# A change to a kernel

A Trainium2 kernel in raw Bass. Each change is traced through the code before it is run; then its result is given, and at the end why.

## The inputs

The reference program's inputs, by name, type and shape:

~~~text
x: float32 [4, 512, 512]
ctx_512: float32 [4, 1601, 128]
L0_attn_wq: float32 [512, 512]
L0_attn_wk: float32 [512, 256]
L0_attn_wv: float32 [512, 256]
L0_attn_wo: float32 [512, 512]
L0_xattn_Wq: float32 [512, 512]
L0_xattn_Wkv_expand: float32 [1024, 128]
L0_xattn_Wout: float32 [512, 512]
L0_ffn_weight1: bfloat16 [1408, 512]
L0_ffn_weight2: bfloat16 [1408, 512]
L0_ffn_weight3: bfloat16 [512, 1408]
~~~

## The kernel

This version passes the check below. Parts that the changes do not touch are left out, as marked.

~~~python
from contextlib import ExitStack
import concourse.bass as bass
from concourse import mybir
F32, F32R, BF16, I32 = mybir.dt.float32, mybir.dt.float32r, mybir.dt.bfloat16, mybir.dt.int32
ALU = mybir.AluOpType
ACT = mybir.ActivationFunctionType
AX = mybir.AxisListType
P = 128
B, S, D = 4, 512, 512
NH, HD = 16, 32
NP = NH // 2
KT = D // P
TT = S // P
L = 128
FF = 1408
FT = FF // P
SCALE = float(HD) ** -0.5
# ... lines 18 to 25 left out
class Chain:
    def __init__(self, eng, sem, base=0):
        self.eng, self.sem, self.base, self.n = eng, sem, base, 0
# ... lines 29 to 32 left out
    def need(self, n=None):
        self.eng.wait_ge(self.sem, self.base + (self.n if n is None else n))
def nf4_stage(nc, w_nat, wq_dram, w_self, xt_dram, wh, wl, xin, xh, xl):
    W, NB, E = 3, FF * D // 64, FF * D // P
# ... lines 37 to 40 left out
    GW = W * E // NG
    GB, GK = GW // 512, GW // 64
    NT = len(NF4_UPTO)
    RING = 5
    HT = GW // P // 2
    MAGIC = 12582912.0
    assert NT % RING == 0 and NG % 2 == 1 and W * E % NG == 0
    flat = nc.dram_tensor("nf4_scalers", (W, NB), BF16).ap()
    flatq = nc.dram_tensor("nf4_scalers_q", (W, NB), BF16).ap()
    ctx = ExitStack()
    with ctx:
        def sb(name, shape, dt):
            return ctx.enter_context(nc.sbuf_tensor(f"nf4_{name}", shape, dt))
        def sem(name):
            return ctx.enter_context(nc.semaphore(f"nf4_{name}"))
        nat = sb("nat", [P, W * E], BF16)
        scal = sb("scal", [P, W * C], BF16)
        rec = sb("rec", [P, W * C], F32)
        dqn = sb("dqn", [P, W * C], BF16)
        tot = sb("tot", [P, W], F32)
        onesq = sb("ones", [P, P], F32)
        ident = sb("ident", [P, P], BF16)
        mean = sb("mean", [P, W], BF16)
        meanf = sb("meanf", [P, W], F32)
        sc = sb("sc", [SB, W, SPB, 64], BF16)
        cen = sb("cen", [SB, W, SPB, 64], BF16)
        amax = sb("amax", [SB, W, SPB], BF16)
        ramax = sb("ramax", [SB, W, SPB], F32)
        qf = sb("qf", [SB, W, SPB], BF16)
        rqf = sb("rqf", [SB, W, SPB], F32)
        qs = sb("qs", [SB, W, SPB, 64], BF16)
        qr = sb("qr", [SB, W, SPB, 64], F32)
        dq = sb("dq", [SB, W, SPB, 64], BF16)
# ... lines 74 to 77 left out
        ws = sb("w_self", [P, KT, wh.shape[2]], F32)
        acc = ctx.enter_context(nc.psum_tensor("nf4_acc", [P, 2, GB * 512], F32))
        tp = ctx.enter_context(nc.psum_tensor("nf4_tp", [P, 2, 512], F32))
        nat_in = [sem(f"nat_in{w}") for w in range(W)]
# ... lines 82 to 85 left out
        ws_in, hi_ok, lo_ok = sem("w_self_in"), sem("w_hi_ok"), sem("w_lo_ok")
# ... lines 87 to 104 left out
        def blocks(t, g):
            at = g * GK
            v = t[:, at:at + GK] if isinstance(g, int) else t[:, bass.ds(at, GK)]
            return v[:, :, None].broadcast_to([P, GK, 64])
        @block.sync
        def _(sp):
            for w in range(W):
                sp.dma_start(nat[:, E * w:E * w + E], w_nat[w]).then_inc(nat_in[w], 16)
            for w in range(W):
                sp.wait_ge(scal_ok, w + 1)
                sp.dma_start(flat_rows(flat, w), by_row(scal, w)).then_inc(flat_out, 16)
            sp.wait_ge(flat_out, 16 * W)
# ... lines 117 to 119 left out
            sp.wait_ge(dq_ok, W)
            sp.dma_start(flatq.rearrange("w (p s k) -> p w s k", p=SB, s=SPB), dq[:, :, :, :]).then_inc(flatq_out, 16)
            sp.wait_ge(flatq_out, 16)
            for w in range(W):
# ... lines 124 to 126 left out
            def stage(g, parity, before):
                sp.wait_ge(tp_free, g * 2 + 4)
                at = g * GW
                sp.dma_start(wq_dram[:, at:at + GW] if isinstance(g, int) else wq_dram[:, bass.ds(at, GW)],
# ... lines 131 to 136 left out
        def _(pool):
# ... lines 138 to 143 left out
            def divide(g, parity):
                at = g * GW
                v = nat[:, at:at + GW] if isinstance(g, int) else nat[:, bass.ds(at, GW)]
# ... lines 147 to 151 left out
            for kt in range(KT):
                pool.wait_ge(hi_ok, kt + 1)
                pool.tensor_tensor(wl[:, kt, :], ws[:, kt, :], wh[:, kt, :].bitcast(F32), ALU.subtract).then_inc(lo_ok, 1)
            pool.wait_ge(lo_ok, KT)
# ... lines 156 to 166 left out
        def _(pe):
            pe.wait_ge(const_ok, 2)
            pe.wait_ge(tot_ok, 1)
            nc.tensor.matmul(tp[:, 0, 0:W], onesq[:, :], tot[:, :], start=True, stop=True).then_inc(sum_ok, 1)
            pe.sem_inc(step_used, RING)
            pe.sem_inc(tp_full, 4)
            def transposes(g, parity):
                pe.wait_ge(round_ok, g + 3)
                for h in range(2):
                    pe.wait_ge(tp_free, g * 2 + (h + 1))
                    for j in range(HT):
                        at = P * (HT * h + j)
                        last = nc.tensor.transpose(tp[:, h, :].bitcast(BF16)[:, P * j:P * j + P],
                                                   wr[:, parity, at:at + P], ident[:, :])
                    last.then_inc(tp_full, 1)
            def stage(g, parity, before, first=False):
                for k in range(NT):
# ... lines 184 to 186 left out
                    for b in range(GB):
                        at = slice(512 * b, 512 * b + 512)
                        last = nc.tensor.matmul(acc[:, parity, at], ident[:, :], steps[:, k % RING, at],
                                                start=k == 0, stop=k == NT - 1)
                    last.then_inc(step_used, 1)
# ... lines 192 to 197 left out
        def _(act):
# ... lines 199 to 206 left out
            for kt in range(KT):
# ... lines 208 to 213 left out
        def _(dve):
            V = nc.vector
            ch = Chain(dve, seq)
            for w in range(W):
                dve.wait_ge(nat_in[w], 16)
                V.tensor_reduce(scal[:, cols(w)], nat[:, E * w:E * w + E].rearrange("p (c k) -> p c k", k=64),
                                AX.X, ALU.max, apply_absolute_value=True).then_inc(scal_ok, 1)
            dve.wait_ge(scal_ok, W)
            V.reduce_sum(tot[:, :], scal[:, :].rearrange("p (w c) -> p w c", w=W), AX.X).then_inc(tot_ok, 1)
            V.reciprocal(rec[:, :], scal[:, :]).then_inc(rec_ok, 1)
            def round_trip(g, parity):
                dve.wait_ge(dqn_in, 16 * W)
# ... lines 226 to 241 left out
            ch.tick(V.tensor_scalar(mean[:, :], tp[:, 0, 0:W], 1.0 / NB, None, ALU.mult))
# ... lines 243 to 246 left out
            for w in range(W):
                ch.tick(V.tensor_scalar(cen[:, w], sc[:, w], meanf[0:SB, w:w + 1], None, ALU.subtract))
            ch.need()
            ch.tick(V.tensor_reduce(amax[:, :, :], cen[:, :, :, :], AX.X, ALU.max, apply_absolute_value=True))
# ... lines 251 to 256 left out
            for w in range(W):
# ... lines 258 to 263 left out
            for w in range(W):
                ch.tick(V.tensor_tensor(dq[:, w], qr[:, w], rqf[:, w, :, None].broadcast_to([SB, SPB, 64]), ALU.mult))
            ch.need()
            for w in range(W):
# ... lines 268 to 272 left out
def attention_stage(nc, tag, cross, weights, x_dram, xt_dram, ctx_dram, rope_dram, out_dram):
    NQ = KT
    NK = 4 if cross else 2
    DV = 512 if cross else 256
    WW = 1024 if cross else 1536
    NS = 5 if cross else 4
    LEAD = 2
    SLOTS = 4
    KS = 2 if cross else 1
    STK = 16 * (6 + 3 * KS)
    PW = 1536 if cross else 2048
    VU = DV * TT // 1024
# ... lines 285 to 289 left out
        wv_at, wo_at = (lambda kt: (kt, 768)), (lambda g: (g, 1024))
    KC = 1 if cross else KT
    NEXT = {2: ["x0", "x1"], 3: ["q0"], 4: ["k0"], 5: ["k1"], 6: ["q1"]} if cross else \
        {2: ["q0"], 3: ["k0"], 4: ["q1"]}
    RAW = [what for p in sorted(NEXT) for what in NEXT[p]]
    VALUES = [f"v{u}" for u in range(VU)]
# ... lines 296 to 308 stand in the diff
            return m * ST_PER + (ST_PRO + (ST_BATCH if more else ST_LAST).index(what) + 1)
        if isinstance(m, int) and m == 0:
# ... lines 311 to 323 stand in the diff
    with ctx:
        def sb(name, shape, dt):
            return ctx.enter_context(nc.sbuf_tensor(f"{tag}_{name}", shape, dt))
        def sem(name):
            return ctx.enter_context(nc.semaphore(f"{tag}_{name}"))
        if cross:
            wh = sb("w_hi", [P, NS, WW], F32R)
            wl = sb("w_lo", [P, NS, WW], F32R)
            xh = sb("x_hi", [P, KT, S], F32R)
            xl = sb("x_lo", [P, KT, S], F32R)
# ... lines 334 to 345 left out
            rtab = sb("rope_tab", [P, 2, S], F32)
        qh = sb("q_hi", [P, NQ, S], F32R)
        ql = sb("q_lo", [P, NQ, S], F32R)
        kh = sb("k_hi", [P, NK, S], F32R)
        kl = sb("k_lo", [P, NK, S], F32R)
        vv = sb("v", [P, TT, DV], F32)
# ... lines 352 to 358 stand in the diff
        pvr = sb("pv_raw", [P, 2, S], F32)
        sumT = sb("sum_T", [P, S], F32)
        rcp = sb("rcp", [P, 16], F32)
        rcpT = sb("rcp_T", [P, S], F32)
        oh = sb("o_hi", [P, NQ, S], F32R)
        ol = sb("o_lo", [P, NQ, S], F32R)
# ... lines 365 to 370 left out
        ones = sb("ones", [P, HD], F32)
        sco = ctx.enter_context(nc.psum_tensor(f"{tag}_scores", [P, 2, 512], F32))
        stt = ctx.enter_context(nc.psum_tensor(f"{tag}_scores_T", [P, 2, 1024], F32))
        pv = ctx.enter_context(nc.psum_tensor(f"{tag}_pv", [P, 2, 512], F32))
        w_in = [sem(f"w_in{s}") for s in range(KT + 2)] if cross else []
        w_hi_ok, w_lo_ok = sem("w_hi_ok"), sem("w_lo_ok")
# ... lines 377 to 379 left out
        c_in, c_split = sem("c_in"), sem("c_split")
        cut = sem("cut")
        swapped, turned, summed = sem("swapped"), sem("raw_cos"), sem("rope_sum")
        hi_ok, o_hi = sem("raw_hi_ok"), sem("o_hi_ok")
        stk = [sem(f"stack_in{s}") for s in range(SLOTS)]
        mro = [sem(f"mrow_in{s}") for s in range(SLOTS)]
# ... lines 386 to 392 stand in the diff
        CONSTS = 5 if cross else 3
        block = ctx.enter_context(nc.Block())
        def loop(eng, body):
            with eng.Fori(0, B - 1) as n:
                body(n, True)
            body(B - 1, False)
# ... lines 399 to 407 stand in the diff
            for i in range(PARTS):
                if i == PARTS - 1:
                    sp.wait_ge(w_in[i - 1], 16)
                sp.dma_start(part_buffer(i), weight_part(weights.rearrange("s p c -> p s c"), i)).then_inc(w_in[i], 16)
            if not cross:
                sp.dma_start(rtab[:, :, :], rope_dram).then_inc(tab_in, 16)
            def load_stacks(m, p, free=None):
                s = p % SLOTS
                tiles = ("q0" if p < 4 else "q1", "k1" if cross and p >= 4 else "k0")
                count = cut_count(m, max(tiles, key=RAW.index))
                if free is not None:
                    sp.wait_ge(st_full, free)
                    sp.sem_inc(slots_free, 1)
                for lo in range(2):
                    if lo:
                        sp.wait_ge(cut, count)
                    elif cross:
                        sp.wait_ge(st_free, st_count(m, max(tiles, key=RAW.index)))
                    else:
                        sp.wait_ge(hi_ok, count)
                    for r in range(2):
                        at = 64 * (p % 2) + HD * r
                        for row, src in ((64, ql),) if lo else ((0, qh), (32, qh)):
                            sp.dma_start(qst[row:row + HD, s, r, :].bitcast(F32),
                                         src[at:at + HD, p // 2, :].bitcast(F32)).then_inc(stk[s], 16)
                    for r in range(KS):
                        at, g = (64 * (p % 2) + HD * r, p // 2) if cross else (HD * (p % 4), p // 4)
                        for row, src in ((32, kl),) if lo else ((0, kh), (64, kh)):
                            sp.dma_start(kst[row:row + HD, s, r, :].bitcast(F32),
                                         src[at:at + HD, g, :].bitcast(F32)).then_inc(stk[s], 16)
            def step(m, p, more):
                if p + SLOTS < NP or more:
                    load_stacks(*((m, p + SLOTS) if p + SLOTS < NP else (m + 1, p + SLOTS - NP)),
                                st_count(m, ("exp", p, 1, 1), more))
# ... lines 442 to 446 left out
            for p in range(SLOTS):
                load_stacks(0, p)
            for p in EARLY:
                step(0, p, True)
            sp.sem_inc(y_out, 32)
            def body(n, more):
                for p in LATE:
                    step(n, p, more)
                if more:
                    for p in EARLY:
                        step(n + 1, p, True)
                store(n)
            loop(sp, body)
            sp.wait_ge(y_out, 32 * B + 32)
        @block.gpsimd
        def _(pool):
# ... lines 463 to 467 left out
            def load_context(m, free=None):
                if free is not None:
# ... lines 470 to 506 left out
            def rotate(m, what):
# ... lines 508 to 511 left out
                pool.wait_ge(st_free, st_count(m, what))
# ... lines 513 to 520 left out
            def lo_of_o(m, g):
                pool.wait_ge(o_hi, m * NQ + (g + 1))
# ... lines 523 to 532 left out
                pool.dma_start(y[:, :, :], x_dram[n].rearrange("(t p) d -> p t d", p=P)).then_inc(res_in, 16)
            def body(n, more):
                if more and cross:
                    load_x(n + 1)
                    load_context(n + 1, (c_split, n + 1))
                if more and not cross:
                    load_turned(n + 1)
# ... lines 540 to 545 stand in the diff
                        lo_of_o(n, p // 2 - 1)
                    if more and not cross:
                        for what in NEXT.get(p, []):
                            rotate(n + 1, what)
                lo_of_o(n, NQ - 1)
            loop(pool, body)
        @block.tensor
        def _(pe):
            T = nc.tensor
            def body(n, more, first=False):
                sc_base = 0 if first else SC_PRO
                st_base = 0 if first else ST_PRO
                nsc, nst = [0], [0]
                def sc_bank():
                    i = nsc[0]
                    nsc[0] += 1
                    if not first or i >= 2:
                        pe.wait_ge(sc_free, n * SC_PER + (sc_base + i - 1))
                    return sco[:, (sc_base + i) % 2, :]
                def st_bank():
                    i = nst[0]
                    nst[0] += 1
                    if not first or i >= 2:
                        pe.wait_ge(st_free, n * ST_PER + (st_base + i - 1))
                    return stt[:, (st_base + i) % 2, :]
                def products(out, a_hi, a_lo, b_hi, b_lo, start, stop):
                    T.matmul(out, a_hi, b_hi, start=start, stop=False)
                    T.matmul(out, a_hi, b_lo, start=False, stop=False)
                    return T.matmul(out, a_lo, b_hi, start=False, stop=stop)
                def maxima(m, p, units):
                    s = p % SLOTS
                    if 0 in units:
                        pe.wait_ge(stk[s], m * (2 * STK) + STK * (p // SLOTS + 1))
                    for u in units:
                        r, t = u // TT, u % TT
                        width = max(256, P * (t + 1)) if cross else S
                        bank = sc_bank()
                        last = T.matmul(bank[:, 0:width], qst[0:96, s, r, P * t:P * t + P],
                                        kst[0:96, s, r if cross else 0, 0:width], start=True, stop=not cross)
                        if cross:
                            last = T.matmul(bank[:, P * t:P * t + P], ident16[:, :], cmask[:, :], start=False, stop=True)
                        last.then_inc(sc_full, 1)
                def turn_maxima(m, p):
                    bank = sc_bank()
# ... lines 590 to 596 stand in the diff
                    for i in range(2):
                        t = 2 * h + i
                        q0, at = ((0, 0), (128, 512), (256, 0), (256, 256))[t] if cross else (0, 512 * i)
                        last = T.matmul(bank[:, at:at + S - q0], kst[0:98, s, r if cross else 0, P * t:P * t + P],
                                        qst[0:98, s, r, q0:S], start=True, stop=not cross)
                        if cross:
                            at += P if t == 3 else 0
                            last = T.matmul(bank[:, at:at + P], cmask[:, :], ident16[:, :], start=False, stop=True)
# ... lines 605 to 624 stand in the diff
                    for i in range(2):
                        for kt in range(KT):
                            c = 512 * i + P * kt
                            last = T.transpose(bank[:, c:c + P], xin[:, 2 * h + i, P * kt:P * kt + P], ident[:, :])
                    last.then_inc(st_full, 1)
                def project(m, what):
                    g0, of_context = 2 * int(what[1]), cross and what[0] == "k"
                    bank = st_bank()
                    if of_context:
                        pe.wait_ge(c_split, m + 1)
                    elif cross:
# ... lines 636 to 638 left out
                    kc = KC if what[0] == "k" else KT
                    for i in range(2):
                        for kt in range(kc):
                            s, c = (wk_at if what[0] == "k" else wq_at)(kt, g0 + i)
                            a_hi, a_lo = (chi[:, :], clo[:, :]) if of_context else (xh[:, kt, :], xl[:, kt, :])
                            last = products(bank[:, 512 * i:512 * i + 512], wh[:, s, c:c + P], wl[:, s, c:c + P],
                                            a_hi, a_lo, kt == 0, kt == kc - 1)
                    last.then_inc(st_full, 1)
                def project_values(m):
                    if cross:
                        pe.wait_ge(c_split, m + 1)
                    for u in range(VU):
                        bank = st_bank()
                        for i in range(TT // VU):
                            t = (TT // VU) * u + i
                            for kt in range(KC):
# ... lines 655 to 657 left out
                                last = products(bank[:, DV * i:DV * i + DV], a_hi, a_lo, wh[:, s, c:c + DV],
                                                wl[:, s, c:c + DV], kt == 0, kt == KC - 1)
                        last.then_inc(st_full, 1)
                def project_out(m):
                    for t0 in range(0, TT, 2):
                        banks = [sc_bank(), sc_bank()]
                        for gs in (range(NQ - 1), (NQ - 1,)):
                            pe.wait_ge(o_ok, m * NQ + gs[-1] + 1)
                            for i in range(2):
                                c = P * (t0 + i)
                                for g in gs:
                                    s, w0 = wo_at(g)
                                    last = products(banks[i], oh[:, g, c:c + P], ol[:, g, c:c + P], wh[:, s, w0:w0 + D],
                                                    wl[:, s, w0:w0 + D], g == 0, g == NQ - 1)
                                if gs[-1] == NQ - 1:
                                    last.then_inc(sc_full, 1)
                def make(m, what):
                    if what[0] == "x":
                        turn_x(m, int(what[1]))
                    else:
                        project(m, what)
                def step(m, p, ahead):
                    back = (m, p - 1) if p > 0 else None if first else (m - 1, NP - 1)
                    if first and p == 0:
# ... lines 682 to 701 stand in the diff
                if first:
                    pe.wait_ge(const_ok, 1)
                    for what in RAW:
                        if cross and what == "q0":
                            pe.wait_ge(w_hi_ok, PARTS - 1)
                            pe.wait_ge(w_lo_ok, PARTS - 1)
                        make(0, what)
                    pe.wait_ge(const_ok, CONSTS)
                    if cross:
                        pe.wait_ge(w_lo_ok, PARTS)
                    maxima(0, 0, range(8))
                    turn_maxima(0, 0)
                    maxima(0, 1, range(8))
                    for p in EARLY:
                        step(0, p, False if p + LEAD >= NP else True)
                    assert (nsc[0], nst[0]) == (SC_PRO, ST_PRO), (nsc, nst)
                    return
                for p in LATE:
                    step(n, p, more)
                if more:
                    for p in EARLY:
# ... lines 723 to 729 stand in the diff
            loop(pe, body)
        @block.scalar
        def _(act):
            def hi_of_weights(i):
                act.wait_ge(w_in[i], 16)
                nc.scalar.activation(weight_part(wh, i), part_buffer(i), ACT.Copy).then_inc(w_hi_ok, 1)
            for i in range(PARTS - 1):
                hi_of_weights(i)
            def body(n, more, first=False):
                nst = [0]
                def full():
                    i = nst[0]
                    nst[0] += 1
                    act.wait_ge(st_full, n * ST_PER + ((0 if first else ST_PRO) + i + 1))
                    return stt[:, ((0 if first else ST_PRO) + i) % 2, :]
                def evacuate(m, what):
                    bank = full()
                    if what[0] == "x":
                        for i in range(2):
                            t = 2 * int(what[1]) + i
                            nc.scalar.activation(xh[:, :, P * t:P * t + P],
                                                 bank[:, 512 * i:512 * i + 512].rearrange("p (k c) -> p k c", c=P), ACT.Copy)
                    if cross and what[0] != "x":
                        hi, g0 = qh if what[0] == "q" else kh, 2 * int(what[1])
                        if not first:
                            for s in range(SLOTS):
                                act.wait_ge(stk[s], (m - 1) * (2 * STK) + STK * (g0 // 2 + 1))
                        nc.scalar.activation(hi[:, g0:g0 + 2, :], bank.rearrange("p (a c) -> p a c", a=2), ACT.Copy)
# ... lines 758 to 763 left out
                    nc.scalar.activation(raw[:, :], bank, ACT.Copy).then_inc(st_free, 1)
                def values(m):
                    for u in range(VU):
                        bank = full()
                        if u == 0 and not first:
                            act.wait_ge(pv_done, m * NP)
                        k = TT // VU
                        nc.scalar.activation(vv[:, k * u:k * u + k, :].rearrange("p a c -> p (a c)"), bank,
                                             ACT.Copy).then_inc(st_free, 1)
                def load_maxima(m, p):
                    act.wait_ge(sc_free, rows_count(m, p))
                    for part in range(2):
                        act.dma_start(qst[96 + part:97 + part, p % SLOTS].rearrange("o r (t c) -> o (r t) c", c=P).bitcast(F32),
                                      mrow[8 * part:8 * part + 8, p % 2, :].bitcast(F32)).then_inc(mro[p % SLOTS], 16)
# ... lines 778 to 808 stand in the diff
                            evacuate(m + 1, what)
                if first:
                    if not cross:
                        act.sem_inc(x_hi, 2)
                    for what in RAW:
                        evacuate(0, what)
                        if what == "x1":
                            hi_of_weights(PARTS - 1)
                    load_maxima(0, 0)
                    if cross:
                        act.wait_ge(w_lo_ok, PARTS)
                    nc.scalar.activation(pvr[:, 0, 0:HD], ones[:, :], ACT.Copy).then_inc(pv_free, 1)
                    for p in EARLY:
                        step(0, p, True)
                    return
                for p in LATE:
                    step(n, p, more)
                if more:
                    for p in EARLY:
                        step(n + 1, p, True)
                else:
                    copy_weighed(n, NQ - 1)
# ... lines 831 to 833 left out
        def _(dve):
            V = nc.vector
            def body(n, more, first=False, base=0):
                ch = Chain(dve, seq, base)
                nsc = [0]
                def full():
                    i = nsc[0]
                    nsc[0] += 1
                    dve.wait_ge(sc_full, n * SC_PER + ((0 if first else SC_PRO) + i + 1))
                    return sco[:, ((0 if first else SC_PRO) + i) % 2, :]
                def lo_of_weights(i):
                    dve.wait_ge(w_hi_ok, i + 1)
                    V.tensor_tensor(weight_part(wl, i), part_buffer(i), weight_part(wh, i).bitcast(F32),
                                    ALU.subtract).then_inc(w_lo_ok, 1)
# ... lines 848 to 852 left out
                def cut_raw(m, what):
                    dve.wait_ge(st_free, st_count(m, what))
# ... lines 855 to 865 left out
                def swap_waits(m, what):
                    dve.wait_ge(st_free, st_count(m, what))
# ... lines 868 to 872 left out
                def rotate_first(what):
# ... lines 874 to 877 left out
                    dve.wait_ge(st_free, st_count(0, what))
# ... lines 879 to 890 left out
                    V.tensor_copy(hi[:, 2 * int(what[1]):2 * int(what[1]) + 2, :], rsum[:, :, :]).then_inc(hi_ok, 1)
                def hi_of_raw(m, what):
                    g0 = 2 * int(what[1])
                    hi = qh if what[0] == "q" else kh
                    dve.wait_ge(summed, cut_count(m, what))
                    if not first:
# ... lines 897 to 908 stand in the diff
                    hi = mparts[:, p % 2, 0:8]
                    ch.tick(V.tensor_scalar(hi, mx[:, p % 2, :], -1.0, None, ALU.mult))
                    ch.need()
                    V.scalar_tensor_tensor(mparts[:, p % 2, 8:16], mx[:, p % 2, :], -1.0, hi.bitcast(F32),
                                           ALU.mult, ALU.subtract).then_inc(m_ok, 1)
                def rows(m, p):
                    bank = full()
                    if not (isinstance(m, int) and m == 0 and p < 2):
                        q = (p - 2) % NP
                        dve.wait_ge(mro[q % SLOTS], (m if p >= 2 else m - 1) * 64 + 32 * (q // SLOTS + 1))
                    V.tensor_copy(mrow[:, p % 2, :], bank[0:16, 0:P]).then_inc(sc_free, 1)
                def normalise(m, g):
                    dve.wait_ge(pv_free, m * NQ + (g + 2))
# ... lines 922 to 933 left out
                def add_residual(m):
                    dve.wait_ge(res_in, m * 16 + 16)
                    for t in range(TT):
                        bank = full()
                        V.tensor_tensor(y[:, t, :], bank, y[:, t, :], ALU.add).then_inc(sc_free, 1)
                        dve.wait_ge(sc_free, n * SC_PER + (SC_PRO + nsc[0]))
# ... lines 940 to 942 left out
                def layer_norm(ts):
# ... lines 944 to 946 left out
                    for t in ts:
                        last = V.tensor_scalar(y[:, t, :], y[:, t, :], mv[:, t, 0:1], nwt[:, 1, t:t + 1],
                                               ALU.subtract, ALU.mult)
                        if t < ts[-1]:
                            ch.tick(last)
                        else:
                            last.then_inc(ln_ok if t == TT - 1 else ln_half, 1)
                def step(m, p, ahead):
                    turn = (m, p + 1) if p + 1 < NP else (m + 1, 0) if ahead else None
# ... lines 956 to 961 stand in the diff
                        swap(m + 1, what)
# ... lines 963 to 970 stand in the diff
                        cut_raw(m + 1, "x0")
                    if p in (2, 4, 6):
                        normalise(m, p // 2 - 1)
                    if p == 0 and not first:
                        normalise(m - 1, NQ - 1)
                        add_residual(m - 1)
                    if p == 1 and not first:
                        layer_norm(range(TT // 2, TT))
                    if ahead:
                        if cross and p == 3:
                            split_context(m + 1)
                if first:
                    for i in range(PARTS - 1):
                        lo_of_weights(i)
                    if cross:
                        split_context(0)
                    for what in RAW:
                        if cross:
                            cut_raw(0, what)
                            if what == "x1":
# ... lines 991 to 999 stand in the diff
                for p in LATE:
                    step(n, p, more)
                if more:
                    for p in EARLY:
                        step(n + 1, p, True)
                else:
                    normalise(n, NQ - 1)
# ... lines 1007 to 1011 left out
            with dve.Fori(0, B - 1) as n:
                used = body(n, True, base=n * SEQ_PER + start)
                assert used == SEQ_PER, used
            body(B - 1, False, base=(B - 1) * SEQ_PER + start)
# ... lines 1016 to 1036 left out
def ffn_stage(nc, wq_dram, x_dram, out_dram):
    E = FF * KT
    TURN = 4
# ... lines 1040 to 1043 left out
    with ctx:
        def sb(name, shape, dt):
            return ctx.enter_context(nc.sbuf_tensor(f"ffn_{name}", shape, dt))
        def sem(name):
            return ctx.enter_context(nc.semaphore(f"ffn_{name}"))
# ... lines 1049 to 1051 left out
        w3 = sb("w3", [P, FT, KT, P], F32R)
        xin = sb("x_in", [P, TT, D], F32)
        xraw = sb("x_turned", [P, KT, S], F32)
        xh = sb("x_hi", [P, KT, S], F32R)
        xl = sb("x_lo", [P, KT, S], F32R)
# ... lines 1057 to 1068 left out
        py = ctx.enter_context(nc.psum_tensor("ffn_py", [P, TT, 512], F32))
# ... lines 1070 to 1080 left out
        def columns(w, part):
            cut_at = P * KT * FIRST
            return slice(E * w, E * w + cut_at) if part == 0 else slice(E * w + cut_at, E * w + E)
        A_PRO, B_PRO = len(A_TURNS), len(B_TURNS)
# ... lines 1085 to 1088 left out
        def loop(eng, body):
            with eng.Fori(0, B - 1) as n:
                body(n, True)
            body(B - 1, False)
        @block.sync
        def _(sp):
            sp.dma_start(xin[:, :, :], x_dram[0].rearrange("(t p) d -> p t d", p=P)).then_inc(x_in, 16)
            for part in range(2):
                if part == 1:
                    sp.wait_ge(x_in, 16)
                for w in range(2):
                    at = columns(w, part)
                    sp.dma_start(wb[:, at], wq_dram[:, at]).then_inc(w_in[2 * part + w], 16)
# ... lines 1102 to 1115 left out
            sp.wait_ge(y_out, 16 * B + 16)
# ... lines 1117 to 1123 left out
        def _(pe):
            T = nc.tensor
# ... lines 1126 to 1133 left out
            def turn(m, n, first):
                pe.wait_ge(x_in, m * 16 + 16)
                for kt in range(KT):
                    a = kt in A_TURNS
                    at = 0 if first else TURN + 1
                    bank = a_bank(n, at + kt, first) if a else b_bank(n, at + kt - A_PRO, first)
                    for t in range(TT):
                        last = T.transpose(bank[:, P * t:P * t + P], xin[:, t, P * kt:P * kt + P], ident[:, :])
                    last.then_inc(a_full if a else b_full, 1)
            def hidden(w, bank, f, full):
                i = 0
                for kt in range(KT):
                    for x in (xh, xl):
                        last = T.matmul(bank, w[:, P * (KT * f + kt):P * (KT * f + kt) + P], x[:, kt, :],
                                        start=i == 0, stop=i == 2 * KT - 1)
                        i += 1
                last.then_inc(full, 1)
            def contribute(n, f):
# ... lines 1152 to 1155 left out
                for t in range(TT):
                    for i, part in enumerate((hhi, hlo)):
                        last = T.matmul(py[:, t, :], part[:, f % 2, P * t:P * t + P], w3[:, f].rearrange("p t c -> p (t c)"),
                                        start=f == 0 and i == 0, stop=f == FT - 1 and i == 1)
                last.then_inc(y_done, 1)
            pe.wait_ge(const_ok, 1)
            turn(0, 0, True)
            pe.wait_ge(w_ok, 2)
            def body(n, more):
                pe.wait_ge(x_hi_ok, n + 1)
                pe.wait_ge(x_lo_ok, n + 1)
                for f in range(FT):
# ... lines 1168 to 1171 left out
                    if more and f == TURN:
                        turn(n + 1, n, False)
# ... lines 1174 to 1178 left out
        def _(act):
            A = nc.scalar
            def turned(n, at, first):
                for j, kt in enumerate(A_TURNS):
                    act.wait_ge(a_full, n * A_USES + ((0 if first else A_PRO) + at + j + 1))
                    A.activation(xraw[:, kt, :], pa[:, ((0 if first else A_PRO) + at + j) % 2, :],
# ... lines 1185 to 1193 left out
            A.activation(w3[:, :, :, :], wb[:, 2 * E:3 * E].rearrange("p (t f c) -> p f t c", t=KT, f=FT), ACT.Copy).then_inc(w_ok2, 1)
# ... lines 1195 to 1207 left out
        def _(dve):
            V = nc.vector
            def turned(n, at, first):
                dve.wait_ge(b_full, n * B_USES + ((0 if first else B_PRO) + at + 1))
                V.tensor_copy(xraw[:, 3, :], pb[:, ((0 if first else B_PRO) + at) % 2, :]).then_inc(b_free, 1)
# ... lines 1213 to 1217 left out
            for part in range(2):
                for w in range(2):
                    at, to = columns(w, part), columns(0, part)
                    dve.wait_ge(w_in[2 * part + w], 16)
                    V.tensor_copy(wd[w][:, to], wb[:, at]).then_inc(w_ok, 1)
# ... lines 1223 to 1234 left out
            def normalise(ch):
                reciprocal_sqrt(V, ch, mv[:, :, 1], nwt, nwi)
                for t in range(TT):
                    last = V.tensor_scalar(y[:, t, :], y[:, t, :], mv[:, t, 0:1], nwt[:, 1, t:t + 1],
                                           ALU.subtract, ALU.mult)
                    last.then_inc(ln_ok if t == TT - 1 else seq, 1)
# ... lines 1241 to 1273 left out
            with dve.Fori(0, B - 1) as n:
                used = body(n, True, n * SEQ_PER + start)
                assert used == SEQ_PER, used
            body(B - 1, False, (B - 1) * SEQ_PER + start)
def build(nc, x, xt, ctx_t, w_self, w_cross, rope, w_nat, out):
    x1 = nc.dram_tensor("x_after_self", (B, S, D), F32).ap()
    x2 = nc.dram_tensor("x_after_cross", (B, S, D), F32).ap()
    wq = nc.dram_tensor("w_nf4", (P, 3 * FF * KT), BF16).ap()
    with ExitStack() as ctx:
        made = [ctx.enter_context(nc.sbuf_tensor(name, [P, KT, width], dt)) for name, width, dt in (
# ... lines 1284 to 1289 left out
def _rope_tables():
    import numpy as np
    inv = (1.0 / 10000.0 ** (np.arange(0, HD, 2, dtype=np.float32) / np.float32(HD))).astype(np.float32)
    ang = np.arange(S, dtype=np.float32)[:, None] * inv[None, :]
    c, s = np.cos(ang).astype(np.float32).T, np.sin(ang).astype(np.float32).T
    cos, sin = np.repeat(c, 2, axis=0), np.repeat(s, 2, axis=0)
    sin[0::2] *= -1.0
    tab = np.stack([np.tile(cos, (P // HD, 1)), np.tile(sin, (P // HD, 1))], axis=1)
# ... lines 1298 to 1323 left out
        args.append(nc.dram_tensor(name, a.shape, mybir.dt.from_np(a.dtype), kind="ExternalInput").ap())
# ... lines 1325 to 1328 left out
~~~

## The check

Each version is built for the chip and then run in the instruction-level simulator with its race detector on. The run must end, and the outputs must be finite and agree with the reference within bounds. A version can fail by a data race, a semaphore race, a deadlock, NaN or inf, wrong values, a read of memory that it has not written, or a refusal by the build. The simulator fills memory that was never written with NaN and refuses most reads of bytes that still belong to an earlier tile.

## Change 1, to the kernel above

~~~diff
--- before.py
+++ after.py
@@ -296,13 +296,19 @@
     ROT = 2
     EARLY, LATE = range(ROT), range(ROT, NP)
     def exps(p):
-        return [("exp", p, r, h) for r in range(2) for h in range(2)]
+        return [("exp", p, h, r) for h in range(2) for r in range(2)]
     TAIL = exps(0) + VALUES + exps(1)
     ST_FIRST = RAW + TAIL
     ST_LAST = [u for p in LATE for u in exps(p)]
     ST_BATCH = [u for p in LATE for u in exps(p) + NEXT.get(p, [])] + TAIL
     ST_PRO, ST_PER = len(ST_FIRST), len(ST_BATCH)
-    SC_PRO, SC_PER = 9 * (LEAD + ROT) - 1, NP * 9 + TT
+    TURNED = [("max", 0), ("max", 1), ("rows",)] + [("max", u) for u in range(2, 8)]
+    def banks_of(p):
+        return [(what[0], (p + (1 if what[0] == "rows" else LEAD)) % NP) for what in TURNED]
+    SC_TAIL = banks_of(0) + [("out", t) for t in range(TT)] + banks_of(1)
+    SC_FIRST = [("max", 0)] * 8 + [("rows", 0)] + [("max", 1)] * 8 + banks_of(0) + banks_of(1)
+    SC_BATCH = [u for p in LATE for u in banks_of(p)] + SC_TAIL
+    SC_PRO, SC_PER = len(SC_FIRST), len(SC_BATCH)
     assert ST_PER % 2 == 0 and SC_PER % 2 == 0
     def st_count(m, what, more=True):
         if isinstance(what, tuple) and what[1] >= ROT:
@@ -311,13 +317,12 @@
             return ST_FIRST.index(what) + 1
         return m * ST_PER + (ST_PRO - ST_PER + ST_BATCH.index(what) + 1)
     def rows_count(m, p):
-        step = p - 1
-        if step >= ROT:
-            return m * SC_PER + (SC_PRO + 9 * (step - ROT) + 1)
+        at = SC_BATCH.index(("rows", p)) + 1
+        if p > ROT:
+            return m * SC_PER + (SC_PRO + at)
         if isinstance(m, int) and m == 0:
-            return 8 + 1 if p == 0 else 8 * LEAD + 2 + 9 * step
-        at = 9 * (NP - 1 - ROT) if p == 0 else 9 * (NP - ROT + step) + (TT if step > 0 else 0)
-        return m * SC_PER + (SC_PRO - SC_PER + at + 1)
+            return SC_FIRST.index(("rows", p)) + 1
+        return m * SC_PER + (SC_PRO - SC_PER + at)
     def cut_count(m, what):
         return m * len(RAW) + (RAW.index(what) + 1)
     ctx = ExitStack()
@@ -352,7 +357,7 @@
         raw = sb("raw", [P, 1024], F32)
         qst = sb("q_stack", [P, SLOTS, 2, S], F32R)
         kst = sb("k_stack", [P, SLOTS, KS, S], F32R)
-        pt = sb("probs", [P, 2, 2, PW], F32)
+        pt = sb("probs", [P, 2, PW], F32)
         mx = sb("mx", [P, 2, 8], F32)
         mparts = sb("m_parts", [P, 2, 16], F32R)
         mrow = sb("m_rows", [16, 2, P], F32R)
@@ -386,7 +391,7 @@
         sc_full, sc_free = sem("sc_full"), sem("sc_free")
         st_full, st_free = sem("st_full"), sem("st_free")
         m_ok = sem("m_ok")
-        pv_done, pv_free = sem("pv_done"), sem("pv_free")
+        pv_half, pv_done, pv_free = sem("pv_half"), sem("pv_done"), sem("pv_free")
         ln_half = sem("ln_half")
         o_ok, res_in, ln_ok, y_out = sem("o_ok"), sem("res_in"), sem("ln_ok"), sem("y_out")
         seq, pseq = sem("seq"), sem("pool_seq")
@@ -399,9 +404,10 @@
         def weight_part(t, i):
             return t[:, KT:KT + 1, :] if i == 0 else t[:, i - 1:i, 0:512] if i <= KT else t[:, 0:KT, 512:1024]
         def part_buffer(i):
-            at, slices, width = (0, 1, WW) if i == 0 else (WW + 512 * (i - 1), 1 if i <= KT else KT, 512)
-            v = pt[:, :, :, :].rearrange("p a b c -> p (a b c)")
-            return v[:, at:at + slices * width].rearrange("p (s c) -> p s c", s=slices)
+            if i > KT:
+                return y[:, :, :]
+            at, width = (0, WW) if i == 0 else (WW + 512 * (i - 1), 512)
+            return pt[:, :, :].rearrange("p a b -> p (a b)")[:, at:at + width].rearrange("p (s c) -> p s c", s=1)
         PARTS = KT + 2 if cross else 0
         @block.sync
         def _(sp):
@@ -540,6 +546,8 @@
                     lo_of_x(n + 1)
                 pool.wait_ge(const_ok, CONSTS)
                 pool.wait_ge(y_out, n * 32 + 32)
+                if cross:
+                    pool.wait_ge(w_lo_ok, PARTS)
                 load_residual(n)
                 for p in LATE:
                     if p % 2 == 0:
@@ -590,7 +598,7 @@
                     pe.wait_ge(m_ok, m * NP + (p + 1))
                     T.transpose(bank[0:16, 0:P], mparts[:, p % 2, :].bitcast(F32), ident[:, :]).then_inc(sc_full, 1)
                 def scores(m, p, u):
-                    s, r, h = p % SLOTS, u // 2, u % 2
+                    s, h, r = p % SLOTS, u // 2, u % 2
                     if u == 0:
                         pe.wait_ge(mro[s], m * 64 + 32 * (p // SLOTS + 1))
                     bank = st_bank()
@@ -605,20 +613,21 @@
                     last.then_inc(st_full, 1)
                 def weigh(m, p, t):
                     if t == 0:
-                        what = VALUES[-1] if p == 0 else ("exp", p, 1, 1)
-                        pe.wait_ge(st_free, st_count(m, what, more))
+                        pe.wait_ge(st_free, st_count(m, VALUES[-1] if p == 0 else ("exp", p, 0, 1)))
                         if p % 2 == 0:
                             pe.wait_ge(pv_free, m * NQ + (p // 2 + 1))
+                    if t == 2:
+                        pe.wait_ge(st_free, st_count(m, ("exp", p, 1, 1), more))
                     q0, at = ((0, 0), (128, 512), (256, 1024), (384, 1408))[t] if cross else (0, 512 * t)
                     for sums in range(2):
                         for r in range(2):
                             c = HD * ((2 * p + r) if cross else p)
                             j = 2 * ((p + sums) % 2) + r
                             lhs = ones[:, :] if sums else vv[:, t, c:c + HD]
-                            last = T.matmul(pv[HD * j:HD * j + HD, sums, q0:S], lhs, pt[:, p % 2, r, at:at + S - q0],
+                            last = T.matmul(pv[HD * j:HD * j + HD, sums, q0:S], lhs, pt[:, r, at:at + S - q0],
                                             start=(t == 0), stop=(t == TT - 1))
-                    if t == TT - 1:
-                        last.then_inc(pv_done, 1)
+                    if t % 2:
+                        last.then_inc(pv_half if t == 1 else pv_done, 1)
                 def turn_x(m, h):
                     bank = st_bank()
                     pe.wait_ge(x_in, m * 16 + 16)
@@ -682,20 +691,28 @@
                         back = None
                     turn = (m, p + 1) if p + 1 < NP else (m + 1, 0) if ahead else None
                     fore = (m, p + LEAD) if p + LEAD < NP else (m + 1, p + LEAD - NP) if ahead else None
-                    for unit in "S0 W0 R0 S1 M0 W1 S2 M1 M2 W2 M3 S3 M4 M5 W3 M6 M7".split():
-                        kind, u = unit[0], int(unit[1])
-                        if kind == "S":
-                            scores(m, p, u)
-                        elif kind == "W" and back:
-                            weigh(*back, u)
-                        elif kind == "R" and turn:
-                            turn_maxima(*turn)
-                        elif kind == "M" and fore:
-                            maxima(*fore, (u,))
+                    def run(units):
+                        for unit in units.split():
+                            kind, u = unit[0], int(unit[1])
+                            if kind == "S":
+                                scores(m, p, u)
+                            elif kind == "B" and back:
+                                weigh(*back, u)
+                            elif kind == "W":
+                                weigh(m, p, u)
+                            elif kind == "R" and turn:
+                                turn_maxima(*turn)
+                            elif kind == "M" and fore:
+                                maxima(*fore, (u,))
+                    run("S0 M0 S1 M1 R0 B2 B3 M2 M3 S2 M4 S3 M5")
                     if p == 0:
+                        run("M6 M7")
                         project_values(m)
                         if not first:
                             project_out(m - 1)
+                        run("W0 W1")
+                    else:
+                        run("W0 W1 M6 M7")
                     if ahead:
                         for what in NEXT.get(p, []):
                             make(m + 1, what)
@@ -723,7 +740,7 @@
                         step(n + 1, p, True)
                     assert (nsc[0], nst[0]) == (SC_PER, ST_PER), (nsc, nst)
                 else:
-                    for t in range(TT):
+                    for t in range(2, TT):
                         weigh(n, NP - 1, t)
                     project_out(n)
             body(0, True, first=True)
@@ -778,31 +795,32 @@
                 def hi_of_x(m, h):
                     act.wait_ge(x_in, m * 16)
                     nc.scalar.activation(xh[:, 2 * h:2 * h + 2, :], xin[:, 2 * h:2 * h + 2, :], ACT.Copy).then_inc(x_hi, 1)
-                def exponentials(m, p, ahead):
-                    for r in range(2):
-                        for h in range(2):
-                            bank = full()
-                            if r == 0 and h == 0 and not (first and p < 2):
-                                act.wait_ge(pv_done, m * NP + (p - 1))
-                            w = (896, 512)[h] if cross else 1024
-                            nc.scalar.activation(pt[:, p % 2, r, 1024 * h:1024 * h + w], bank[:, 0:w], ACT.Exp,
-                                                 scale=SCALE).then_inc(st_free, 1)
-                            if not cross and p == 2 and ahead and r == 0:
-                                hi_of_x(m + 1, h)
-                        if r == 0 and (p + 1 < NP or ahead):
-                            load_maxima(*((m, p + 1) if p + 1 < NP else (m + 1, 0)))
+                def exponential(m, p, h, r):
+                    bank = full()
+                    if r == 0 and not (first and p == 0):
+                        act.wait_ge(pv_done if h else pv_half, m * NP + p)
+                    w = (896, 512)[h] if cross else 1024
+                    nc.scalar.activation(pt[:, r, 1024 * h:1024 * h + w], bank[:, 0:w], ACT.Exp,
+                                         scale=SCALE).then_inc(st_free, 1)
                 def copy_weighed(m, g):
                     act.wait_ge(pv_done, m * NP + (2 * g + 2))
                     if not (isinstance(m, int) and m == 0 and g == 0):
                         act.wait_ge(o_ok, m * NQ + g)
                     nc.scalar.activation(pvr[:, :, :], pv[:, :, :], ACT.Copy).then_inc(pv_free, 1)
                 def step(m, p, ahead):
-                    exponentials(m, p, ahead)
+                    for r in range(2):
+                        exponential(m, p, 0, r)
                     if p in (2, 4, 6):
                         copy_weighed(m, p // 2 - 1)
+                    if p == 0 and not first:
+                        copy_weighed(m - 1, NQ - 1)
+                    if p + 1 < NP or ahead:
+                        load_maxima(*((m, p + 1) if p + 1 < NP else (m + 1, 0)))
+                    for r in range(2):
+                        exponential(m, p, 1, r)
+                        if not cross and p == 2 and ahead:
+                            hi_of_x(m + 1, r)
                     if p == 0:
-                        if not first:
-                            copy_weighed(m - 1, NQ - 1)
                         values(m)
                     if ahead:
                         for what in NEXT.get(p, []):
@@ -897,12 +915,11 @@
                         for s in range(SLOTS):
                             dve.wait_ge(stk[s], (m - 1) * (2 * STK) + STK * ((1 if what == "k0" else g0 // 2) + 1))
                     V.tensor_copy(hi[:, g0:g0 + 2, :], rsum[:, :, :]).then_inc(hi_ok, 1)
-                def maxima(p):
-                    for r in range(2):
-                        for t in range(TT):
-                            bank = full()
-                            out = mx[:, p % 2, 4 * r + t:4 * r + t + 1]
-                            V.reduce_max(out, bank[:, 0:P * (t + 1)] if cross else bank, AX.X).then_inc(sc_free, 1)
+                def maxima(p, units):
+                    for u in units:
+                        t = u % TT
+                        bank = full()
+                        V.reduce_max(mx[:, p % 2, u:u + 1], bank[:, 0:P * (t + 1)] if cross else bank, AX.X).then_inc(sc_free, 1)
                     return nsc[0]
                 def cut_maxima(p, uses):
                     dve.wait_ge(sc_free, n * SC_PER + ((0 if first else SC_PRO) + uses))
@@ -956,6 +973,9 @@
                     rotated = [] if cross or not ahead else NEXT.get(p - 1, [])
                     for what in rotated:
                         swap_waits(m + 1, what)
+                    fore = (p + LEAD) % NP if p + LEAD < NP or ahead else None
+                    if fore is not None:
+                        maxima(fore, range(2))
                     if turn:
                         rows(*turn)
                     for what in rotated:
@@ -963,8 +983,8 @@
                     for what in NEXT.get(p - 1, []) if cross and ahead else ():
                         if what != "x0":
                             cut_raw(m + 1, what)
-                    if p + LEAD < NP or ahead:
-                        cut_maxima((p + LEAD) % NP, maxima((p + LEAD) % NP))
+                    if fore is not None:
+                        cut_maxima(fore, maxima(fore, range(2, 8)))
                     for what in rotated:
                         hi_of_raw(m + 1, what)
                     if cross and p == 2 and ahead:
@@ -991,9 +1011,9 @@
                                 lo_of_weights(PARTS - 1)
                         else:
                             rotate_first(what)
-                    cut_maxima(0, maxima(0))
+                    cut_maxima(0, maxima(0, range(8)))
                     rows(0, 0)
-                    cut_maxima(1, maxima(1))
+                    cut_maxima(1, maxima(1, range(8)))
                     for p in EARLY:
                         step(0, p, True)
                     return ch.n
~~~

### Trace

1. Hunks in order.
- `exps` turns from r-major to h-major; `TURNED`, `banks_of`, `SC_FIRST` and `SC_BATCH` replace the arithmetic for `SC_PRO` and `SC_PER`.
- `rows_count` is computed from those lists.
- `pt` goes from [P,2,2,PW] to [P,2,PW]. New semaphore `pv_half`.
- `part_buffer` puts the last weight part in `y`; pool waits `w_lo_ok` before `load_residual`.
- `scores` takes h = u//2, r = u%2.
- `weigh` has waits at t == 0 and t == 2, reads single-buffered `pt`, and increments `pv_half` at t = 1 and `pv_done` at t = 3.
- PE `step`: new order, with own W0 W1 in the step and the previous pair's B2 B3. Tail: `range(2, TT)`.
- ACT: `exponential` per (h, r), `copy_weighed` and `load_maxima` between halves.
- DVE: `maxima(p, units)`, two units before `rows` and six after.

2. Does the weight staging still fit? Cross has PW = 1536, so `pt` holds 3072 floats. Part 0 takes 0..1023, parts 1 to 4 take 1024 + 512(i-1), ending at 3072: exact. Part 5 is `y[:, :, :]`, read as [P,4,512] beside `t[:, 0:KT, 512:1024]`, the same shape. The readers are `hi_of_weights(5)` and `lo_of_weights(5)`; the latter waits `w_hi_ok` 6 and brings `w_lo_ok` to 6. Pool overwrites `y` only after `pool.wait_ge(w_lo_ok, PARTS)`, and ACT writes `pt` first after `act.wait_ge(w_lo_ok, PARTS)`. Ordered.

3. Do PE and DVE agree on score banks? PE issues M0 M1 R0 M2 M3 M4 M5 M6 M7, then four output banks when p == 0. DVE does `maxima(fore, range(2))`, `rows`, `maxima(fore, range(2, 8))`, then `add_residual` at p == 0. Same order. `SC_FIRST` has 8+1+8+9+9 = 35 entries, the old 9*4-1; `SC_BATCH` has 72+4 = 76, also the old value.

4. Is single-buffered `pt` protected? ACT half 0 of pair p waits `pv_half` ≥ m*8+p, which is W1 of pair p-1, issued in step p-1. Half 1 waits `pv_done` ≥ m*8+p, which is B3 of pair p-1, issued in step p ahead of S2. For self, t = 0,1 read columns 0..1023 and t = 2,3 read 1024..2047, matching the halves. For cross, t = 0 and 1 read 0..895 and t = 2 and 3 read 1024..1279 and 1408..1535, inside ACT's writes of 896 and 512 columns. The write-after-read order holds through `act.wait_ge(pv_done if h else pv_half, m * NP + p)`.

5. Are those reads ordered after ACT's writes? At t == 0 the wait is `st_count(m, VALUES[-1] if p == 0 else ("exp", p, 0, 1))`; at t == 2 it is `st_count(m, ("exp", p, 1, 1), more)`. The removed t == 0 line passed `more`; the new one leaves the default `more=True`. `st_count` chooses `(ST_BATCH if more else ST_LAST).index(what)` for p ≥ ROT. Question: what does that give in the last batch, `body(B - 1, False)`, where no `NEXT` units run?

6. Self stage, m = 3, counts relative to `m * ST_PER + ST_PRO`. `NEXT` is {2: q0, 3: k0, 4: q1}. In `ST_BATCH`, exps(2) take 1-4, q0 5, exps(3) 6-9, k0 10, exps(4) 11-14, q1 15, exps(5) 16-19. The t == 0 waits therefore ask:
- p = 2: 2, right.
- p = 3: 7, while the true count of ("exp",3,0,1) is 6. S2 and S3 were issued before W0, and ACT's half 1 of pair 3 needs `pv_done` of pair 2, so the count rises to 8. Late but met.
- p = 4: 12, true count 10. All four exponentials of pair 4 bring it to 12. Met exactly.
- p = 5: 17, true count 14. With every exponential of pair 5 done, `st_free` stands at 16.

7. Can anything else raise `st_free` to 17 there? The next increment is `exponential(3, 6, 0, 0)`. It waits `pv_half` ≥ 3*8+6 = 30, the increment of W1 of pair 5. PE is in order and sits at W0 of pair 5, before W1, and also before S0 of step 6, which ACT's `full()` needs through `st_full`. The evacuations of `NEXT` units happen only when `ahead`, which is False. `values` runs only at p == 0. So PE waits for ACT and ACT for PE, for ever.

8. Is it avoided in the looped batches? With `more` True, `ST_BATCH` is what really runs, so those pass this wait. The prologue handles only p < ROT, where `st_count` does not use `more`. The stall is thus in batch 3, pair 5, on every schedule. Cross would stall a pair sooner: `NEXT` has x0, x1 after pair 2 and q0 after pair 3, so pair 4 asks for 4+2+4+1+2 = 13 while at most 12 can arrive.

9. `rows_count` under the same test. For p = 7 it returns `SC_PRO + SC_BATCH.index(("rows", 7)) + 1` = 35 + 36 + 2 + 1. In the last batch step 6 has `fore` None, so max 0 and max 1 are absent from both PE and DVE; `rows` of pair 7 is use 37, not 39. `load_maxima(3, 7)` waits for 3*76+35+39 = 302 while `sc_free` stops at 300. Further increments come only from `add_residual`, which needs the attention of pair 7, and its `scores` wait `mro`. A second cycle, lying one step behind the first; the old formula gave 9*4+1 = 37 because rows came first in a step.

10. Remaining places. `copy_weighed(m-1, 3)` at p == 0 waits `pv_done` of B3 in that step, and W0 of pair 0 waits `pv_free` m*4+1, which that copy supplies, so pv is not overwritten early. `project_out(m-1)` precedes W0 and depends on that copy, which ACT makes after half 0 only: no cycle. The final `range(2, TT)` matches W0 W1 already done in step 7. The prologue's `rows_count(0, p)` gives 9 for p = 0 (8 maxima and rows) and 8+1+8+3 = 20 for p = 1: max 0, max 1, rows, correct. `load_stacks`' slot release does not bear on the finding.

11. Weighing. No unordered access was found in the prologue or looped batches, so the forecast is that execution reaches the last self-attention batch and stops at W0 of pair 5, where `st_free` can reach 16 of a wanted 17. That is certain on every schedule, and the step-9 cycle stands behind it. A race in an unprinted line is the only competing outcome. The expected failure is a deadlock.

Verdict before the run: it deadlocks (chance of passing: 2 in 100).

### Result

The version deadlocked.

~~~text
DeadlockException: Deadlock detected!
simulate(): machine quiescent with 46 timeline(s) still parked — deadlock:
  core 0 I-1098: parked on SemWait { wait: SyncWait { sync_type: semaphore, id: 162, ant_name: Some("self_ln_half"), wait_mode: sem_ge_imm, wait_value: Some(4), wait_reg: None }, receive_overhead_ns: 0 }
  core 0 I-1236: parked on SemWait { wait: SyncWait { sync_type: semaphore, id: 145, ant_name: Some("self_o_hi_ok"), wait_mode: sem_ge_imm, wait_value: Some(15), wait_reg: None }, receive_overhead_ns: 35 }
  core 0 I-2585: parked on SemWait { wait: SyncWait { sync_type: semaphore, id: 157, ant_name: Some("self_st_free"), wait_mode: sem_ge_imm, wait_value: Some(137), wait_reg: None }, receive_overhead_ns: 29 }
[cut]
~~~

## Trying a fix

Steps 6 and 7 found it: `self_st_free` parked at 137 is 3*36+12+17, the wanted 17 of pair 5. The repair must pass `more` there. The message list is cut; step 9's same slip, 302 against 300, needs a last-batch list in `rows_count`.

~~~diff
--- before.py
+++ after.py
@@ -309,4 +309,5 @@
     SC_FIRST = [("max", 0)] * 8 + [("rows", 0)] + [("max", 1)] * 8 + banks_of(0) + banks_of(1)
     SC_BATCH = [u for p in LATE for u in banks_of(p)] + SC_TAIL
+    SC_LAST = [u for p in LATE for u in banks_of(p) if p + LEAD < NP or u[0] == "rows"]
     SC_PRO, SC_PER = len(SC_FIRST), len(SC_BATCH)
     assert ST_PER % 2 == 0 and SC_PER % 2 == 0
@@ -317,6 +318,6 @@
             return ST_FIRST.index(what) + 1
         return m * ST_PER + (ST_PRO - ST_PER + ST_BATCH.index(what) + 1)
-    def rows_count(m, p):
-        at = SC_BATCH.index(("rows", p)) + 1
+    def rows_count(m, p, more=True):
+        at = (SC_BATCH if more else SC_LAST).index(("rows", p)) + 1
         if p > ROT:
             return m * SC_PER + (SC_PRO + at)
@@ -614,5 +615,5 @@
                 def weigh(m, p, t):
                     if t == 0:
-                        pe.wait_ge(st_free, st_count(m, VALUES[-1] if p == 0 else ("exp", p, 0, 1)))
+                        pe.wait_ge(st_free, st_count(m, VALUES[-1] if p == 0 else ("exp", p, 0, 1), more))
                         if p % 2 == 0:
                             pe.wait_ge(pv_free, m * NQ + (p // 2 + 1))
@@ -788,6 +789,6 @@
                         nc.scalar.activation(vv[:, k * u:k * u + k, :].rearrange("p a c -> p (a c)"), bank,
                                              ACT.Copy).then_inc(st_free, 1)
-                def load_maxima(m, p):
-                    act.wait_ge(sc_free, rows_count(m, p))
+                def load_maxima(m, p, more=True):
+                    act.wait_ge(sc_free, rows_count(m, p, more))
                     for part in range(2):
                         act.dma_start(qst[96 + part:97 + part, p % SLOTS].rearrange("o r (t c) -> o (r t) c", c=P).bitcast(F32),
@@ -816,5 +817,5 @@
                         copy_weighed(m - 1, NQ - 1)
                     if p + 1 < NP or ahead:
-                        load_maxima(*((m, p + 1) if p + 1 < NP else (m + 1, 0)))
+                        load_maxima(*((m, p + 1, ahead) if p + 1 < NP else (m + 1, 0)))
                     for r in range(2):
                         exponential(m, p, 1, r)
~~~

Pair 5's W0 now asks for 14, which its first two exponentials supply. In step 6 `rows_count` gives 35+37, so the wait is 300, which `sc_free` reaches. Looped batches and the prologue keep their counts, since `ahead` is True there. The remaining risk is the cross stage, which the first run never reached: its weights staged in `y`, or a race in a left-out line. A pass is likely. Chance of passing: 86 in 100.

The patched version passed the check.

The run confirms that the patched version ends and agrees with the reference, cross stage included. It does not prove the `rows_count` hunks singly, since no run had `more` restored alone; it was not run on a chip. The patch cures both counts, adds no wait and gives up nothing of the change. The default `more=True` remains in `st_count` and now stands in `rows_count` and `load_maxima`, so a call that leaves the argument out would again be accepted without an error of its own.

## Why change 1 failed

The rule comes from the code: a wait must not ask for more increments than can precede it. Two things protected these lines before the change. The removed t == 0 wait passed `more`. The removed `rows_count` needed no such flag, because `rows` came first in each DVE step, ahead of the maxima that the last batch drops; the new order puts two of them in front. A chip would hang too: the Trainium skill's page on debugging Trainium hangs names unsatisfiable semaphore waits among the causes.

The trace in hindsight. The forecast of a deadlock was right, and steps 5 to 7 decided it; their figures hold. Step 9's 302 against 300 recounts from the code: the first run stopped before it, and the patched version mends it without showing it alone. Step 8's 13 against 12 for cross also recounts, though no run met it. The pass of the patched version bears out the single-buffered `pt` order of step 4 and the staging of step 2, where the shape of `y` was inferred from its uses.

To carry over. When a wait's target comes from a list of planned increments, recount it for the last loop trip, where the units made for the next batch are absent, and check that every call still passes the flag that selects the shorter list.
